# First full version of the pipelined macaron kernel (expert FFN, selective scan, expert FFN) on five hand-synchronised engines

A Trainium2 kernel in raw Bass, reviewed for correctness before it was run.

## The reference

~~~python
import numpy as np
import jax
import jax.numpy as jnp
def _softmax(x, axis=-1):
    return jax.nn.softmax(x, axis=axis)
def _gelu(x):
    return jax.nn.gelu(x, approximate=True)
def _silu(x):
    return jax.nn.silu(x)
def _sigmoid(x):
    return jax.nn.sigmoid(x)
def _layernorm(x, axis=-1, eps=1e-05):
    m = jnp.mean(x, axis=axis, keepdims=True)
    v = jnp.var(x, axis=axis, keepdims=True)
    return (x - m) / jnp.sqrt(v + eps)
def _scatter_add(tgt, idx, src, axis=0):
    return tgt.at[idx].add(src)
def _segment_sum(src, seg, n):
    return jax.ops.segment_sum(src, seg, n)
kernel_name = 'mk_macaron_d1_jaxref_r8_e6e42c'
def setup_inputs(seed: int=0):
    np.random.seed(seed)
    _w = jnp.asarray
    def _L0_attn_setup():
        import jax, jax.numpy as jnp
        import numpy as np
        H = 128
        D_IN = 256
        N = 16
        K = 4
        R = 128
        EPS = 1e-06
        def _rmsnorm(x, w):
            var = jnp.mean(jnp.square(x), axis=-1, keepdims=True)
            return x * jax.lax.rsqrt(var + EPS) * w
        def _selective_scan(x, dt, Bm, Cm, A_log, D_param):
            A = -jnp.exp(A_log)
            def step(h, inp):
                dt_t, B_t, C_t, x_t = inp
                dA = jnp.exp(dt_t[..., None] * A[None])
                h = dA * h + (dt_t * x_t)[..., None] * B_t[:, None, :]
                y = jnp.einsum('bdn,bn->bd', h, C_t)
                return (h, y)
            B_, L_, d = x.shape
            h0 = jnp.zeros((B_, d, A.shape[1]), jnp.float32)
            xs = (dt.swapaxes(0, 1), Bm.swapaxes(0, 1), Cm.swapaxes(0, 1), x.swapaxes(0, 1))
            _, ys = jax.lax.scan(step, h0, xs)
            return ys.swapaxes(0, 1) + D_param * x
        key = jax.random.key(seed)
        ks = jax.random.split(key, 12)
        B, L = (2, 256)
        s = lambda *sh: 1.0 / np.sqrt(sh[-1])
        inp = {'x': jax.random.normal(ks[0], (B, L, H), jnp.float32), 'norm_w': jnp.ones((H,), jnp.float32), 'in_proj_w': jax.random.normal(ks[1], (2 * D_IN, H), jnp.float32) * s(H), 'conv_w': jax.random.normal(ks[2], (D_IN, 1, K), jnp.float32) * s(K), 'conv_b': jnp.zeros((D_IN,), jnp.float32), 'x_proj_w': jax.random.normal(ks[3], (R + 2 * N, D_IN), jnp.float32) * s(D_IN), 'dt_proj_w': jax.random.normal(ks[4], (D_IN, R), jnp.float32) * D_IN ** (-0.5), 'dt_proj_b': jax.random.uniform(ks[5], (D_IN,), jnp.float32, 0.001, 0.1), 'A_log': jnp.log(jnp.broadcast_to(jnp.arange(1, N + 1, dtype=jnp.float32), (D_IN, N))), 'D_param': jnp.ones((D_IN,), jnp.float32), 'out_proj_w': jax.random.normal(ks[6], (H, D_IN), jnp.float32) * s(D_IN)}
        return inp
    _L0_attn_in = _L0_attn_setup()
    def _L0_ffn_setup():
        import jax, jax.numpy as jnp
        import numpy as np
        H = 128
        I = 128
        E = 8
        key = jax.random.key(seed)
        ks = jax.random.split(key, 8)
        s = 0.02
        x = jax.random.normal(ks[0], (4, 256, H), dtype=jnp.float32)
        Wg = jax.random.normal(ks[1], (H, E), dtype=jnp.float32) * s
        bg = jnp.zeros((E,), dtype=jnp.float32)
        W1 = jax.random.normal(ks[2], (E, H, I), dtype=jnp.float32) * s
        b1 = jnp.zeros((E, I), dtype=jnp.float32)
        W2 = jax.random.normal(ks[3], (E, I, H), dtype=jnp.float32) * s
        b2 = jnp.zeros((E, H), dtype=jnp.float32)
        return {'x': x, 'Wg': Wg, 'bg': bg, 'W1': W1, 'b1': b1, 'W2': W2, 'b2': b2}
    _L0_ffn_in = _L0_ffn_setup()
    _d = {'L0_attn_x': _L0_attn_in['x'], 'L0_attn_norm_w': _L0_attn_in['norm_w'], 'L0_attn_in_proj_w': _L0_attn_in['in_proj_w'], 'L0_attn_conv_w': _L0_attn_in['conv_w'], 'L0_attn_conv_b': _L0_attn_in['conv_b'], 'L0_attn_x_proj_w': _L0_attn_in['x_proj_w'], 'L0_attn_dt_proj_w': _L0_attn_in['dt_proj_w'], 'L0_attn_dt_proj_b': _L0_attn_in['dt_proj_b'], 'L0_attn_A_log': _L0_attn_in['A_log'], 'L0_attn_D_param': _L0_attn_in['D_param'], 'L0_attn_out_proj_w': _L0_attn_in['out_proj_w'], 'L0_ffn_Wg': _L0_ffn_in['Wg'], 'L0_ffn_bg': _L0_ffn_in['bg'], 'L0_ffn_W1': _L0_ffn_in['W1'], 'L0_ffn_b1': _L0_ffn_in['b1'], 'L0_ffn_W2': _L0_ffn_in['W2'], 'L0_ffn_b2': _L0_ffn_in['b2']}
    _x0 = _d['L0_attn_x']
    _d['L0_attn_x'] = jax.random.normal(jax.random.fold_in(jax.random.key(seed), 1), (32, 256, 128), dtype=_x0.dtype)
    del _x0
    return _d
def reference(L0_attn_x, L0_attn_norm_w, L0_attn_in_proj_w, L0_attn_conv_w, L0_attn_conv_b, L0_attn_x_proj_w, L0_attn_dt_proj_w, L0_attn_dt_proj_b, L0_attn_A_log, L0_attn_D_param, L0_attn_out_proj_w, L0_ffn_Wg, L0_ffn_bg, L0_ffn_W1, L0_ffn_b1, L0_ffn_W2, L0_ffn_b2):
    def _L0_attn_ref(x, norm_w, in_proj_w, conv_w, conv_b, x_proj_w, dt_proj_w, dt_proj_b, A_log, D_param, out_proj_w):
        import jax, jax.numpy as jnp
        import numpy as np
        H = 128
        D_IN = 256
        N = 16
        K = 4
        R = 128
        EPS = 1e-06
        def _rmsnorm(x, w):
            var = jnp.mean(jnp.square(x), axis=-1, keepdims=True)
            return x * jax.lax.rsqrt(var + EPS) * w
        def _selective_scan(x, dt, Bm, Cm, A_log, D_param):
            A = -jnp.exp(A_log)
            def step(h, inp):
                dt_t, B_t, C_t, x_t = inp
                dA = jnp.exp(dt_t[..., None] * A[None])
                h = dA * h + (dt_t * x_t)[..., None] * B_t[:, None, :]
                y = jnp.einsum('bdn,bn->bd', h, C_t)
                return (h, y)
            B_, L_, d = x.shape
            h0 = jnp.zeros((B_, d, A.shape[1]), jnp.float32)
            xs = (dt.swapaxes(0, 1), Bm.swapaxes(0, 1), Cm.swapaxes(0, 1), x.swapaxes(0, 1))
            _, ys = jax.lax.scan(step, h0, xs)
            return ys.swapaxes(0, 1) + D_param * x
        residual = x
        xn = _rmsnorm(x, norm_w)
        xz = xn @ in_proj_w.T
        x_path, z_path = jnp.split(xz, 2, axis=-1)
        xc = x_path.swapaxes(1, 2)
        xc = jax.lax.conv_general_dilated(xc, conv_w, window_strides=(1,), padding=[(K - 1, 0)], feature_group_count=D_IN, dimension_numbers=('NCH', 'OIH', 'NCH'))
        xc = xc + conv_b[None, :, None]
        x_path = jax.nn.silu(xc.swapaxes(1, 2))
        x_dbl = x_path @ x_proj_w.T
        dt_x, Bm, Cm = (x_dbl[..., :R], x_dbl[..., R:R + N], x_dbl[..., R + N:])
        dt = jax.nn.softplus(dt_x @ dt_proj_w.T + dt_proj_b)
        y = _selective_scan(x_path.astype(jnp.float32), dt.astype(jnp.float32), Bm.astype(jnp.float32), Cm.astype(jnp.float32), A_log.astype(jnp.float32), D_param.astype(jnp.float32))
        y = y.astype(x.dtype) * jax.nn.silu(z_path)
        return y @ out_proj_w.T + residual
    def _L0_ffn_ref(x, Wg, bg, W1, b1, W2, b2):
        import jax, jax.numpy as jnp
        import numpy as np
        H = 128
        I = 128
        E = 8
        B, S, Hd = x.shape
        xf = x.reshape(-1, Hd)
        logits = xf @ Wg + bg
        gates = jax.nn.softmax(logits, axis=-1)
        idx = jnp.argmax(gates, axis=-1)
        h = jax.nn.gelu(jnp.einsum('th,ehi->tei', xf, W1) + b1, approximate=False)
        y = jnp.einsum('tei,eih->teh', h, W2) + b2
        out = jnp.take_along_axis(y, idx[:, None, None], axis=1)[:, 0, :]
        return out.reshape(B, S, Hd)
    x = L0_attn_x
    x = x + 0.5 * _L0_ffn_ref(_layernorm(x, axis=-1), L0_ffn_Wg, L0_ffn_bg, L0_ffn_W1, L0_ffn_b1, L0_ffn_W2, L0_ffn_b2)
    x = x + _L0_attn_ref(_layernorm(x, axis=-1), L0_attn_norm_w, L0_attn_in_proj_w, L0_attn_conv_w, L0_attn_conv_b, L0_attn_x_proj_w, L0_attn_dt_proj_w, L0_attn_dt_proj_b, L0_attn_A_log, L0_attn_D_param, L0_attn_out_proj_w)
    x = x + 0.5 * _L0_ffn_ref(_layernorm(x, axis=-1), L0_ffn_Wg, L0_ffn_bg, L0_ffn_W1, L0_ffn_b1, L0_ffn_W2, L0_ffn_b2)
    return x
_drawn_inputs = setup_inputs
def setup_inputs(seed=0):
    import zlib
    import numpy as np
    out = dict(_drawn_inputs(seed))
    spreads = {'L0_attn_norm_w': (1.0, 0.2),
     'L0_attn_conv_b': (0.0, 0.1),
     'L0_attn_D_param': (1.0, 0.2),
     'L0_ffn_bg': (0.0, 0.1),
     'L0_ffn_b1': (0.0, 0.8),
     'L0_ffn_b2': (0.0, 0.1)}
    factors = {'L0_attn_dt_proj_b': 8.0, 'L0_ffn_W1': 2.864}
    for name, (base, spread) in spreads.items():
        noise = np.random.default_rng([zlib.crc32(name.encode()), seed]).standard_normal(out[name].shape)
        drawn = base * np.exp(spread * noise) if base else spread * noise
        out[name] = jnp.asarray(drawn.astype(out[name].dtype))
    for name, factor in factors.items():
        out[name] = (out[name] * factor).astype(out[name].dtype)
    return out
~~~

## The kernel

A first version; none has passed the check yet.

The kernel computes both half-weighted top-1 expert FFNs and the Mamba-style block for 16 chunks of 512 tokens, with X resident in SBUF. Each iteration overlaps work on chunks i-2 to i+3 across 16 slots: 16 scan states, 16 expert units, and 18 users of two shared PSUM banks. Steady-state iterations run in a two-body hardware loop whose semaphore targets are linear in the trip. Expert selection is a one-hot matmul that adds the bias or -1e30 before Gelu, and bf16 triples carry biases, B and C at nearly fp32 precision.

~~~python
from contextlib import ExitStack
import concourse.bass as bass
import numpy as np
from concourse import mybir
F32 = mybir.dt.float32
BF16 = mybir.dt.bfloat16
ALU = mybir.AluOpType
ACT = mybir.ActivationFunctionType
AX_X = mybir.AxisListType.X
P = 128
H = 128
L = 256
NTOK = 32 * L
CH = 2 * L
NB = CH // L
J = CH // P
NCH = NTOK // CH
DI = 256
HF = DI // P
N = 16
SLOTS = N
K = 4
R = 128
E = 8
BIG = 1.0e30
LN_EPS, RMS_EPS = 1e-5, 1e-6
FIRST, LAST = -3, NCH + 1
LOOP0, LOOP1 = 2, NCH - 4
G_SEQ = [("ln_p", 1, 1), ("out", 0, -1), ("x1", 1, 1), ("x0", 0, 1), ("z0", 0, 1), ("z1", 1, 1),
         ("dtx", 0, 1), ("bc", 1, 1), ("y_f1", 0, 2), ("dt0", 0, 1), ("dt1", 1, 1), ("y_f2", 0, -2),
         ("ln_f1", 1, 3), ("ln_f2", 0, -1), ("gate_f1", 1, 3), ("gate_f2", 0, -1),
         ("oh_f1", 1, 3), ("oh_f2", 0, -1)]
G_AT = {name: (bank, off) for name, bank, off in G_SEQ}
UNITS = [0, 2, 1, 2, 2, 2, 2, 1, 1, 2, 1, 0, 0, 0, 0, 0]
UNITS[8] += 2 * E - sum(UNITS)
FRONT = {0: 3, 1: -1}
EXPERT = {0: 2, 1: -2}
def g_uses(i, name):
    bank = G_AT[name][0]
    n = sum(0 <= k + off < NCH for k in range(FIRST, i) for _, b, off in G_SEQ if b == bank)
    for other, b, off in G_SEQ:
        if other == name:
            return n
        n += b == bank and 0 <= i + off < NCH
G_EACH = [sum(b == bank for _, b, _ in G_SEQ) for bank in range(2)]
class Iteration:
    def __init__(self, i0, turn=None):
        self.i0, self.turn = i0, turn
    def value(self, at_i0, each):
        return at_i0 if self.turn is None else at_i0 + 2 * each * self.turn
    def has(self, off):
        return 0 <= self.i0 + off < NCH
    def wait(self, eng, sem, off, each, k):
        n = each * (self.i0 + off) + k
        if n > 0:
            eng.wait_ge(sem, self.value(n, each))
    def wait_full(self, eng, g_full, name):
        bank = G_AT[name][0]
        eng.wait_ge(g_full[bank], self.value(g_uses(self.i0, name) + 1, G_EACH[bank]))
    def wait_read(self, eng, g_free, name):
        bank = G_AT[name][0]
        eng.wait_ge(g_free[bank], self.value(g_uses(self.i0, name) + 1, G_EACH[bank]))
    def wait_free(self, eng, g_free, name):
        bank, n = G_AT[name][0], g_uses(self.i0, name)
        if n > 0:
            eng.wait_ge(g_free[bank], self.value(n, G_EACH[bank]))
    def tiles(self, off, j=0, n=J):
        return bass.ds(self.value(J * (self.i0 + off) + j, J), n)
def schedule(eng, body):
    for i in range(FIRST, LOOP0):
        body(Iteration(i))
    with eng.Fori(0, (LOOP1 - LOOP0) // 2) as turn:
        body(Iteration(LOOP0, turn))
        body(Iteration(LOOP0 + 1, turn))
    for i in range(LOOP0 + (LOOP1 - LOOP0) // 2 * 2, LAST + 1):
        body(Iteration(i))
def slot_units(s):
    at = sum(UNITS[:s])
    return [(u // E, u % E) for u in range(at, at + UNITS[s])]
def macaron_kernel(nc, x, winT, wxT, wdtT, woT, norm_w, conv_w, conv_b, dt_b, a_log, d_param,
                   wg, bg, w1, b1, w2, b2, ident, rank, pick, diag, block, out):
    with ExitStack() as ctx:
        def sb(name, shape, dt=F32):
            return ctx.enter_context(nc.sbuf_tensor(name, shape, dt))
        def psum(name, shape):
            return ctx.enter_context(nc.psum_tensor(name, shape, F32))
        def sem(name):
            return ctx.enter_context(nc.semaphore(name))
        X = sb("X", [P, NCH * J, H])
        Win = sb("Win", [P, 2 * DI])
        Wx = sb("Wx", [P, HF, R])
        Wbc = sb("Wbc", [P, HF, 3 * 2 * N])
        Wdt = sb("Wdt", [P, DI])
        Wo = sb("Wo", [P, HF, H])
        Wn = sb("Wn", [P, 1])
        Wc = sb("Wc", [P, HF, K])
        Bc = sb("Bc", [P, HF])
        Bdt = sb("Bdt", [P, HF])
        A = sb("A", [P, HF, N])
        D = sb("D", [P, HF])
        Wg = sb("Wg", [P, E])
        Bg = sb("Bg", [P, J * E])
        W1 = sb("W1", [P, E, P])
        W2 = sb("W2", [P, E, H])
        b_part = sb("b_part", [3 * E, 2, P], BF16)
        Lm = sb("Lm", [3 * E, E, P], BF16)
        Id = sb("Id", [P, P])
        Idb = sb("Idb", [P, P], BF16)
        Rank = sb("Rank", [P, J * E])
        Pick = sb("Pick", [3 * 2 * N, 2 * N, P], BF16)
        ticket = sb("ticket", [P, 2])
        eps = sb("eps", [P, 2, J])
        half = sb("half", [P, 2 * J])
        stat = sb("stat", [P, 3, J, 6])
        mv = sb("mv", [P, 3, J, 2])
        vt = sb("vt", [P, 3, J])
        rstd = sb("rstd", [P, 3, J])
        rms = sb("rms", [P, 2, J])
        xn = sb("xn", [P, 2, J, H])
        xnT = sb("xnT", [P, 2, CH])
        xrT = sb("xrT", [P, CH])
        lg = sb("lg", [P, 2, J, E])
        eq = sb("eq", [P, 2, J, E])
        mx = sb("mx", [P, 2, 2, J])
        oh = sb("oh", [P, 2, J, 3, E], BF16)
        ohT = sb("ohT", [3 * E, 2, CH], BF16)
        hs = sb("hs", [P, 2, CH])
        yT = sb("yT", [P, CH])
        xp = sb("xp", [P, HF, NB, K - 1 + L])
        xs = sb("xs", [P, 2, HF, NB, L])
        zs = sb("zs", [P, 2, HF, CH])
        T3 = sb("T3", [3 * 2 * N, 2, CH], BF16)
        sp = sb("sp", [P, HF, CH])
        dt = sb("dt", [P, HF, NB, L])
        dtx = sb("dtx", [P, 2, HF, CH])
        dA = sb("dA", [P, N, HF, NB, L])
        hb = sb("hb", [P, 4, HF, CH])
        pair = sb("pair", [P, 2, HF, CH])
        y2 = sb("y2", [P, HF, CH])
        set_buf = [hb[0:3 * E, k].rearrange("p h t -> p (h t)") for k in range(3)]
        Diag = set_buf[0].rearrange("p (e i) -> p e i", e=E)
        Block = set_buf[1].rearrange("p (e i) -> p e i", e=E)
        b_raw = set_buf[2][:, 0:2 * P].rearrange("p (n i) -> p n i", n=2)
        b_rest = set_buf[2][:, 2 * P:4 * P].rearrange("p (n i) -> p n i", n=2)
        xr = sp[:, 0, :].rearrange("p (j h) -> p j h", j=J)
        xn_p = sp[:, 1, :].rearrange("p (j h) -> p j h", j=J)
        dxs = y2[:, 0, :]
        t_rest = y2[0:3 * 2 * N, 1, :]
        G = [psum(f"G{b}", [P, CH]) for b in range(2)]
        PH = psum("PH", [P, CH])
        PY = psum("PY", [P, CH])
        PB = psum("PB", [P, CH])
        PC = psum("PC", [P, CH])
        Y = psum("Y", [P, HF, CH])
        Gb = [g[:, :].bitcast(BF16) for g in G]
        weights_in = sem("weights_in")
        zeroed = sem("zeroed")
        set_up = sem("set_up")
        a_exp = sem("a_exp")
        x_in = sem("x_in")
        x_final = sem("x_final")
        x_out = sem("x_out")
        g_full = [sem(f"g{b}_full") for b in range(2)]
        g_free = [sem(f"g{b}_free") for b in range(2)]
        names = ["f1", "f2", "p"]
        stats = [sem(f"stats_{w}") for w in names]
        moments = [sem(f"moments_{w}") for w in names]
        pool_ln = [sem(f"pool_ln_{w}") for w in names]
        scale_ready = [sem(f"scale_{w}") for w in names]
        normed = [sem(f"normed_{w}") for w in names]
        rms_normed = sem("rms_normed")
        residual = sem("residual")
        gate = [sem(f"gate_{w}") for w in names[:2]]
        pre_act = [sem(f"pre_act_{w}") for w in names[:2]]
        gelu = [sem(f"gelu_{w}") for w in names[:2]]
        w2_done = [sem(f"w2_done_{w}") for w in names[:2]]
        y_copied = [sem(f"y_copied_{w}") for w in names[:2]]
        conv = sem("conv")
        silu_x = sem("silu_x")
        t_part = sem("t_part")
        t_ready = sem("t_ready")
        relu = sem("relu")
        soft = sem("soft")
        dt_ready = sem("dt_ready")
        dtx_ready = sem("dtx_ready")
        decay = sem("decay")
        b_full = sem("b_full")
        c_full = sem("c_full")
        bx = sem("bx")
        scan = sem("scan")
        prod = sem("prod")
        paired = sem("paired")
        summed = sem("summed")
        yd = sem("yd")
        gated = sem("gated")
        loads = [(Win[:, :], winT), (Wx[:, :, :], wxT[:, 0:R].rearrange("(k p) m -> p k m", p=P)),
                 *[(Wbc[:, :, 2 * N * r:2 * N * (r + 1)], wxT[:, R:R + 2 * N].rearrange("(k p) m -> p k m", p=P))
                   for r in range(3)],
                 (Wdt[:, :], wdtT), (Wo[:, :, :], woT.rearrange("(k p) m -> p k m", p=P)),
                 (Wn[:, :], norm_w), (Wc[:, :, :], conv_w.rearrange("(k p) m -> p k m", p=P)),
                 (Bc[:, :], conv_b), (Bdt[:, :], dt_b),
                 (A[:, :, :], a_log.rearrange("(k p) m -> p k m", p=P)), (D[:, :], d_param),
                 (Wg[:, :], wg), (Bg[:, :], bg),
                 (W1[:, :, :], w1.rearrange("e h i -> h e i")), (W2[:, :, :], w2.rearrange("e i h -> i e h")),
                 *[(b_raw[E * r:E * (r + 1), n, :], b) for r in range(3) for n, b in enumerate((b1, b2))],
                 (Diag[:, :, :], diag), (Block[:, :, :], block), (Id[:, :], ident),
                 (Rank[:, :], rank), (Pick[:, :, :], pick)]
        N_ZERO = 7
        N_SET = 8
        blk = ctx.enter_context(nc.Block())
        @blk.sync
        def _(sp_):
            for dst, src in loads:
                sp_.dma_start(dst, src).then_inc(weights_in, 16)
            xd = x.rearrange("(t p) h -> p t h", p=P)
            od = out.rearrange("(t p) h -> p t h", p=P)
            sp_.dma_start(X[:, 0:J, :], xd[:, 0:J, :]).then_inc(x_in, 16)
            with sp_.Fori(1, NCH) as c:
                sp_.wait_ge(x_in, 16 * c)
                sp_.dma_start(X[:, bass.ds(J * c, J), :], xd[:, bass.ds(J * c, J), :]).then_inc(x_in, 16)
            with sp_.Fori(0, NCH) as c:
                sp_.wait_ge(x_in, 16 * NCH)
                sp_.wait_ge(x_final, c + 1)
                sp_.dma_start(od[:, bass.ds(J * c, J), :], X[:, bass.ds(J * c, J), :]).then_inc(x_out, 16)
            sp_.wait_ge(x_out, 16 * NCH)
        @blk.tensor
        def _(pe):
            pe.wait_ge(set_up, N_SET)
            pe.wait_ge(weights_in, 16 * len(loads))
            def transposes(it, name, src):
                b = G_AT[name][0]
                it.wait_free(pe, g_free, name)
                for j in range(J):
                    last = nc.tensor.transpose(G[b][:, P * j:P * (j + 1)], src(j), Id[:, :])
                last.then_inc(g_full[b], 1)
            def product(it, name, rows, terms, wait=True):
                b = G_AT[name][0]
                it.wait_free(pe, g_free, name)
                for k, (lhsT, rhs) in enumerate(terms):
                    last = nc.tensor.matmul(G[b][0:rows, :], lhsT, rhs, start=k == 0, stop=k == len(terms) - 1)
                last.then_inc(g_full[b], 1)
            def first_product(it, w, e):
                off = EXPERT[w]
                if e == 0:
                    pass
                    oh_use = f"oh_f{w + 1}"
                    before = Iteration(it.i0 - 1, it.turn)
                    before.wait_read(pe, g_free, oh_use)
                    if w == 1 and it.has(EXPERT[0]):
                        it.wait(pe, gelu[0], EXPERT[0], E, E)
                else:
                    it.wait(pe, gelu[w], off, E, e)
                nc.tensor.matmul(PH[:, :], Lm[:, e, :], ohT[:, w, :], start=True, stop=False)
                nc.tensor.matmul(PH[:, :], W1[:, e, :], xnT[:, w, :], start=False, stop=True) \
                    .then_inc(pre_act[w], 1)
            def second_product(it, w, e):
                off = EXPERT[w]
                it.wait(pe, gelu[w], off, E, e + 1)
                if e == 0:
                    if w == 0:
                        it.wait(pe, y_copied[1], -3, 1, 1)
                    elif it.i0 + 2 < NCH:
                        it.wait(pe, y_copied[0], 2, 1, 1)
                    else:
                        pe.wait_ge(y_copied[0], NCH)
                    nc.tensor.matmul(PY[:, :], b_part[:, 1, :], ohT[:, w, :], start=True, stop=False)
                nc.tensor.matmul(PY[:, :], W2[:, e, :], hs[:, e % 2, :], start=False, stop=e == E - 1) \
                    .then_inc(w2_done[w], 1)
            def y_transposes(it, w):
                it.wait(pe, y_copied[w], EXPERT[w], 1, 1)
                transposes(it, f"y_f{w + 1}", lambda j: yT[:, P * j:P * (j + 1)])
            def broadcast_b(it, off, n):
                c = (it.i0 + off) % 2
                if n == 0:
                    it.wait(pe, t_ready, off, 1, 1)
                it.wait(pe, bx, off, N, n)
                nc.tensor.matmul(PB[:, :], Pick[:, n, :], T3[:, c, :], start=True, stop=True).then_inc(b_full, 1)
            def broadcast_c(it, n):
                it.wait(pe, prod, 0, N, n)
                nc.tensor.matmul(PC[:, :], Pick[:, N + n, :], T3[:, it.i0 % 2, :], start=True, stop=True) \
                    .then_inc(c_full, 1)
            def sum_pair(it, off, q):
                if q == 0:
                    it.wait(pe, yd, off, HF, 0)
                it.wait(pe, paired, off, N // 2, q + 1)
                for h in range(HF):
                    last = nc.tensor.matmul(Y[:, h, :], Id[:, :], pair[:, q % 2, h, :],
                                            start=q == 0, stop=q == N // 2 - 1)
                last.then_inc(summed, 1)
            def body(it):
                waiting = []
                for s in range(SLOTS):
                    if it.has(0):
                        broadcast_c(it, s)
                        if s < N - 1:
                            broadcast_b(it, 0, s + 1)
                    if s == N - 1 and it.has(1):
                        broadcast_b(it, 1, 0)
                    for w, e in slot_units(s):
                        if it.has(EXPERT[w]):
                            first_product(it, w, e)
                            waiting.append((w, e))
                        while len(waiting) > 1:
                            second_product(it, *waiting.pop(0))
                    if not slot_units(s) or (0, E - 1) in waiting and not it.has(EXPERT[1]):
                        while waiting:
                            second_product(it, *waiting.pop(0))
                    if s == 1 and it.has(-1):
                        sum_pair(it, -1, N // 2 - 1)
                    if s % 2 and s > 1 and it.has(0):
                        sum_pair(it, 0, (s - 3) // 2)
                    c = (it.i0 + 1) % 2
                    if s == 2 and it.has(1):
                        it.wait(pe, rms_normed, 1, 1, 1)
                        transposes(it, "ln_p", lambda j: xr[:, j, :])
                    if s == 3 and it.has(-1):
                        it.wait(pe, gated, -1, 1, 1)
                        it.wait_free(pe, g_free, "out")
                        for j in range(J):
                            for h in range(HF):
                                last = nc.tensor.matmul(G[0][:, P * j:P * (j + 1)], y2[:, h, P * j:P * (j + 1)],
                                                        Wo[:, h, :], start=h == 0, stop=h == HF - 1)
                        last.then_inc(g_full[0], 1)
                    if s == 3 and it.has(1):
                        it.wait_read(pe, g_free, "ln_p")
                        product(it, "x1", P, [(Win[:, P:2 * P], xrT[:, :])])
                    if s == 4 and it.has(1):
                        product(it, "x0", P, [(Win[:, 0:P], xrT[:, :])])
                    if s == 5 and it.has(1):
                        product(it, "z0", P, [(Win[:, 2 * P:3 * P], xrT[:, :])])
                        product(it, "z1", P, [(Win[:, 3 * P:4 * P], xrT[:, :])])
                    if s == 8 and it.has(1):
                        it.wait(pe, silu_x, 1, 1, 1)
                        xsc = xs[:, c].rearrange("p h b l -> p h (b l)")
                        product(it, "dtx", P, [(Wx[:, h, :], xsc[:, h, :]) for h in range(HF)])
                        product(it, "bc", 3 * 2 * N, [(Wbc[:, h, :], xsc[:, h, :]) for h in range(HF)])
                    if s == 9 and it.has(2):
                        y_transposes(it, 0)
                    if s == 9 and it.has(1):
                        it.wait_read(pe, g_free, "dtx")
                        for h in range(HF):
                            product(it, f"dt{h}", P, [(Wdt[:, P * h:P * (h + 1)], dxs[:, :])])
                    if s == 11 and it.has(-2):
                        y_transposes(it, 1)
                    for w in range(2):
                        if s == 12 and it.has(FRONT[w]):
                            it.wait(pe, normed[w], FRONT[w], 1, 1)
                            transposes(it, f"ln_f{w + 1}", lambda j: xn[:, w, j, :])
                    for w in range(2):
                        if s == 13 and it.has(FRONT[w]):
                            name = f"gate_f{w + 1}"
                            b = G_AT[name][0]
                            it.wait_read(pe, g_free, f"ln_f{w + 1}")
                            for j in range(J):
                                last = nc.tensor.matmul(G[b][:, E * j:E * (j + 1)], xnT[:, w, P * j:P * (j + 1)],
                                                        Wg[:, :], start=True, stop=True)
                            last.then_inc(g_full[b], 1)
                    for w in range(2):
                        if s == 15 and it.has(FRONT[w]):
                            name = f"oh_f{w + 1}"
                            b = G_AT[name][0]
                            it.wait(pe, gate[w], FRONT[w], 5, 5)
                            it.wait_free(pe, g_free, name)
                            for j in range(J):
                                last = nc.tensor.transpose(Gb[b][0:3 * E, P * j:P * (j + 1)],
                                                           oh[:, w, j].rearrange("p r e -> p (r e)"), Idb[:, :])
                            last.then_inc(g_full[b], 1)
            schedule(pe, body)
        @blk.scalar
        def _(act):
            act.wait_ge(weights_in, 16 * len(loads))
            nc.scalar.activation(A[:, :, :], A[:, :, :], ACT.Exp).then_inc(a_exp, 1)
            act.wait_ge(set_up, N_SET)
            act.wait_ge(zeroed, N_ZERO)
            def copy_out(it, name, dst, rows=P):
                b = G_AT[name][0]
                it.wait_full(act, g_full, name)
                nc.scalar.copy(dst, G[b][0:rows, :]).then_inc(g_free[b], 1)
            def y_copy(it, w):
                off = EXPERT[w]
                it.wait(act, w2_done[w], off, E, E)
                if w == 1 and it.has(2):
                    it.wait_full(act, g_full, "y_f1")
                if w == 0 and it.has(-3):
                    Iteration(it.i0 - 1, it.turn).wait_full(act, g_full, "y_f2")
                if w == 1 and not it.has(2) and it.has(-3):
                    Iteration(it.i0 - 1, it.turn).wait_full(act, g_full, "y_f2")
                if w == 0 and not it.has(-3) and it.has(1):
                    Iteration(it.i0 - 1, it.turn).wait_full(act, g_full, "y_f1")
                nc.scalar.copy(yT[:, :], PY[:, :]).then_inc(y_copied[w], 1)
            def decays(it, states):
                for n in states:
                    it.wait(act, scan, 0, N, n + 1)
                    for h in range(HF):
                        nc.scalar.activation(dA[:, n, h, :, 1:L], dt[:, h, :, 1:L], ACT.Exp,
                                             scale=A[:, h, n:n + 1]).then_inc(decay, 1)
            def body(it):
                c = (it.i0 + 1) % 2
                for s in range(SLOTS):
                    for w, e in slot_units(s):
                        if it.has(EXPERT[w]):
                            if e >= 2:
                                it.wait(act, w2_done[w], EXPERT[w], E, e - 1)
                            it.wait(act, pre_act[w], EXPERT[w], E, e + 1)
                            nc.scalar.activation(hs[:, e % 2, :], PH[:, :], ACT.Gelu).then_inc(gelu[w], 1)
                            if w == 1 and e == 1 and it.has(EXPERT[0]):
                                y_copy(it, 0)
                    if s == 7 and it.has(EXPERT[0]) and not it.has(EXPERT[1]):
                        y_copy(it, 0)
                    if s == 2 and it.has(1):
                        copy_out(it, "ln_p", xrT[:, :])
                    if it.has(1) and s in (3, 4):
                        h = 4 - s
                        b = h
                        it.wait(act, conv, 1, 2 * (K - 1), 0)
                        it.wait(act, yd, -1, HF, HF)
                        it.wait_full(act, g_full, f"x{h}")
                        src = G[b][:, :].rearrange("p (b l) -> p b l", b=NB)
                        nc.scalar.copy(xp[:, h, :, K - 1:K - 1 + L], src)
                        nc.scalar.activation(xs[:, c, h], src, ACT.Identity, scale=Wc[:, h, K - 1:K],
                                             bias=Bc[:, h:h + 1]).then_inc(g_free[b], 1)
                    if s == 7 and it.has(1):
                        it.wait(act, gated, -1, 1, 1)
                        for h in range(HF):
                            it.wait_full(act, g_full, f"z{h}")
                            nc.scalar.activation(zs[:, c, h, :], G[h][:, :], ACT.Silu).then_inc(g_free[h], 1)
                        it.wait(act, conv, 1, 2 * (K - 1), 2 * (K - 1))
                        nc.scalar.activation(xs[:, c], xs[:, c], ACT.Silu).then_inc(silu_x, 1)
                    if s == 8 and it.has(1):
                        if it.has(-1):
                            it.wait_full(act, g_full, "out")
                        copy_out(it, "dtx", dxs[:, :])
                        it.wait(act, prod, -1, N, N)
                        it.wait_full(act, g_full, "bc")
                        nc.scalar.copy(T3[:, c, :], G[1][0:3 * 2 * N, :]).then_inc(t_part, 1)
                        it.wait_read(act, g_free, "bc")
                        nc.scalar.copy(T3[0:2 * 2 * N, c, :], t_rest[0:2 * 2 * N, :]).then_inc(t_part, 1)
                    if s == 10 and it.has(1):
                        it.wait(act, residual, 1, 1, 1)
                        for h in range(HF):
                            it.wait(act, relu, 1, HF, h + 1)
                            nc.scalar.activation(sp[:, h, :], G[h][:, :], ACT.Abs, bias=Bdt[:, h:h + 1]) \
                                .then_inc(g_free[h], 1)
                    if s == 11 and it.has(EXPERT[1]):
                        y_copy(it, 1)
                    if s == 11 and it.has(1):
                        for h in range(HF):
                            it.wait_read(act, g_free, f"dt{h}")
                        nc.scalar.activation(sp[:, :, :], sp[:, :, :], ACT.Exp, scale=-1.0).then_inc(soft, 1)
                        it.wait(act, soft, 1, 2, 1)
                        nc.scalar.activation(sp[:, :, :], sp[:, :, :], ACT.Ln, bias=1.0).then_inc(soft, 1)
                    for w in range(2):
                        if s == 12 and it.has(FRONT[w]):
                            copy_out(it, f"ln_f{w + 1}", xnT[:, w, :])
                    if s == 13 and it.has(1):
                        it.wait(act, dt_ready, 1, 1, 1)
                    if it.has(1) and s >= 13:
                        decays(it, {13: range(0, 5), 14: range(5, 10), 15: range(10, N)}[s])
            schedule(act, body)
        @blk.vector
        def _(dve):
            nc.vector.memset(dA[:, :, :, :, 0:1], 0.0).then_inc(zeroed, 1)
            nc.vector.memset(xp[:, :, :, 0:K - 1], 0.0).then_inc(zeroed, 1)
            nc.vector.memset(half[:, :], -0.5).then_inc(zeroed, 1)
            nc.vector.memset(eps[:, 0], LN_EPS).then_inc(zeroed, 1)
            nc.vector.memset(eps[:, 1], RMS_EPS).then_inc(zeroed, 1)
            nc.vector.memset(ticket[:, 0:1], 0.0).then_inc(zeroed, 1)
            dve.wait_ge(weights_in, 16 * len(loads))
            nc.vector.tensor_copy(Idb[:, :], Id[:, :]).then_inc(zeroed, 1)
            dve.wait_ge(a_exp, 1)
            nc.vector.tensor_scalar(A[:, :, :], A[:, :, :], -1.0, None, ALU.mult).then_inc(set_up, 1)
            nc.vector.tensor_scalar(Win[:, :], Win[:, :], Wn[:, 0:1], None, ALU.mult).then_inc(set_up, 1)
            nc.vector.tensor_copy(b_part[:, :, :], b_raw[:, :, :]).then_inc(set_up, 1)
            dve.wait_ge(set_up, 3)
            nc.vector.tensor_tensor(b_rest[0:2 * E], b_raw[0:2 * E], b_part[0:2 * E], ALU.subtract).then_inc(set_up, 1)
            dve.wait_ge(set_up, 4)
            nc.vector.tensor_copy(b_part[0:2 * E], b_rest[0:2 * E]).then_inc(set_up, 1)
            dve.wait_ge(set_up, 5)
            nc.vector.tensor_tensor(b_part[0:E], b_rest[0:E], b_part[0:E], ALU.subtract).then_inc(set_up, 1)
            dve.wait_ge(set_up, 6)
            nc.vector.tensor_tensor(Diag[:, :, :], Diag[:, :, :],
                                    b_part[:, 0:1, :].broadcast_to([3 * E, E, P]), ALU.mult).then_inc(set_up, 1)
            dve.wait_ge(set_up, 7)
            nc.vector.tensor_tensor(Lm[:, :, :], Diag[:, :, :], Block[:, :, :], ALU.add).then_inc(set_up, 1)
            dve.wait_ge(set_up, N_SET)
            dve.wait_ge(zeroed, N_ZERO)
            def norm_stats(it, w, off):
                if w == 0:
                    dve.wait_ge(set_up, N_SET)
                    it.wait(dve, x_in, off, 16, 16)
                for j in range(J):
                    last = nc.vector.bn_stats(stat[:, w, j, :], X[:, it.tiles(off, j, 1), :])
                last.then_inc(stats[w], 1)
                it.wait(dve, stats[w], off, 1, 1)
                it.wait(dve, scale_ready[w], off, 1, 0)
                nc.vector.tensor_copy(ticket[:, 1:2], ticket[:, 0:1])
                for j in range(J):
                    last = nc.vector.bn_aggr(mv[:, w, j, :], stat[:, w, j, :])
                last.then_inc(moments[w], 1)
            def normalize(it, w, off, dst, scale, done):
                for j in range(J):
                    last = nc.vector.tensor_scalar(dst[:, j:j + 1, :], X[:, it.tiles(off, j, 1), :],
                                                   mv[:, w, j, 0:1], scale[:, j:j + 1], ALU.subtract, ALU.mult)
                last.then_inc(done, 1)
            def state_bx(it, off, n):
                c = (it.i0 + off) % 2
                if n == 0:
                    it.wait(dve, dtx_ready, off, 1, 1)
                it.wait(dve, b_full, off, N, n + 1)
                it.wait(dve, paired, off, N // 2, (n - 4) // 2 + 1)
                nc.vector.tensor_tensor(hb[:, n % 4], dtx[:, c], PB[:, None, :].broadcast_to([P, HF, CH]),
                                        ALU.mult).then_inc(bx, 1)
            def state_scan(it, n):
                it.wait(dve, decay, 0, HF * N, HF * (n + 1))
                it.wait(dve, bx, 0, N, n + 1)
                h = hb[:, n % 4].rearrange("p h t -> p (h t)")
                nc.vector.tensor_tensor_scan(h, dA[:, n].rearrange("p h b l -> p (h b l)"), h, 0.0,
                                             ALU.mult, ALU.add).then_inc(scan, 1)
            def state_prod(it, n):
                it.wait(dve, c_full, 0, N, n + 1)
                it.wait(dve, scan, 0, N, n + 1)
                nc.vector.tensor_tensor(hb[:, n % 4], hb[:, n % 4], PC[:, None, :].broadcast_to([P, HF, CH]),
                                        ALU.mult).then_inc(prod, 1)
            def convolve(it, k):
                c = (it.i0 + 1) % 2
                for h in (1, 0):
                    if k == 0:
                        it.wait_read(dve, g_free, f"x{h}")
                    else:
                        it.wait(dve, conv, 1, 2 * (K - 1), 2 * k - h)
                    nc.vector.scalar_tensor_tensor(xs[:, c, h], xp[:, h, :, k:k + L], Wc[:, h, k:k + 1],
                                                   xs[:, c, h], ALU.mult, ALU.add).then_inc(conv, 1)
            def one_hot(it, w):
                off, name = FRONT[w], f"gate_f{w + 1}"
                b = G_AT[name][0]
                it.wait_full(dve, g_full, name)
                nc.vector.tensor_tensor(lg[:, w].rearrange("p j e -> p (j e)"), G[b][:, 0:J * E], Bg[:, :],
                                        ALU.add).then_inc(g_free[b], 1)
                it.wait_read(dve, g_free, name)
                nc.vector.tensor_reduce(mx[:, w, 0], lg[:, w], AX_X, ALU.max).then_inc(gate[w], 1)
                it.wait(dve, gate[w], off, 5, 1)
                nc.vector.tensor_tensor(eq[:, w], lg[:, w], mx[:, w, 0, :, None].broadcast_to([P, J, E]),
                                        ALU.is_ge).then_inc(gate[w], 1)
                it.wait(dve, gate[w], off, 5, 2)
                nc.vector.tensor_tensor(eq[:, w], eq[:, w], Rank[:, :].rearrange("p (j e) -> p j e", j=J),
                                        ALU.mult).then_inc(gate[w], 1)
                it.wait(dve, gate[w], off, 5, 3)
                nc.vector.tensor_reduce(mx[:, w, 1], eq[:, w], AX_X, ALU.max).then_inc(gate[w], 1)
                it.wait(dve, gate[w], off, 5, 4)
                nc.vector.tensor_tensor(oh[:, w], eq[:, w, :, None, :].broadcast_to([P, J, 3, E]),
                                        mx[:, w, 1, :, None, None].broadcast_to([P, J, 3, E]),
                                        ALU.is_equal).then_inc(gate[w], 1)
            def one_hot_out(it, w):
                name = f"oh_f{w + 1}"
                b = G_AT[name][0]
                it.wait_full(dve, g_full, name)
                nc.vector.tensor_copy(ohT[:, w, :], Gb[b][0:3 * E, 0:CH]).then_inc(g_free[b], 1)
            def add_to_x(it, name, off, scale):
                b = G_AT[name][0]
                it.wait_full(dve, g_full, name)
                xc = X[:, it.tiles(off), :]
                nc.vector.scalar_tensor_tensor(xc, G[b][:, :].rearrange("p (j h) -> p j h", j=J), scale, xc,
                                               ALU.mult, ALU.add).then_inc(g_free[b], 1)
            def body(it):
                c = (it.i0 + 1) % 2
                for s in range(SLOTS):
                    if it.has(0):
                        state_scan(it, s)
                        if s < N - 1:
                            state_bx(it, 0, s + 1)
                        state_prod(it, s)
                    if s == 0 and it.has(1):
                        dve.wait_ge(set_up, N_SET)
                        Iteration(it.i0 - 1, it.turn).wait_read(dve, g_free, "y_f1")
                        norm_stats(it, 2, 1)
                    if s == 1 and it.has(1):
                        it.wait(dve, scale_ready[2], 1, 1, 1)
                        normalize(it, 2, 1, xr, rms[:, 1], rms_normed)
                        normalize(it, 2, 1, xn_p, rstd[:, 2], normed[2])
                    if s == 2 and it.has(-1):
                        it.wait(dve, summed, -1, N // 2, N // 2)
                        cc = (it.i0 - 1) % 2
                        for h in range(HF):
                            nc.vector.scalar_tensor_tensor(
                                y2[:, h, :], xs[:, cc, h].rearrange("p b l -> p (b l)"), D[:, h:h + 1], Y[:, h, :],
                                ALU.mult, ALU.add).then_inc(yd, 1)
                    if s == 4 and it.has(-1):
                        it.wait(dve, residual, -1, 1, 1)
                        add_to_x(it, "out", -1, 1.0)
                    if s in (5, 6) and it.has(1):
                        for k in {5: (0, 1), 6: (2,)}[s]:
                            convolve(it, k)
                    if s == 8 and it.has(1):
                        it.wait(dve, t_part, 1, 2, 1)
                        nc.vector.tensor_tensor(t_rest[:, :], G[1][0:3 * 2 * N, :], T3[:, c, :],
                                                ALU.subtract).then_inc(g_free[1], 1)
                        it.wait(dve, t_part, 1, 2, 2)
                        nc.vector.tensor_tensor(T3[0:2 * N, c, :], t_rest[0:2 * N, :], T3[0:2 * N, c, :],
                                                ALU.subtract).then_inc(t_ready, 1)
                    if s == 9 and it.has(2):
                        add_to_x(it, "y_f1", 2, 0.5)
                    if s == 9 and it.has(3):
                        norm_stats(it, 0, 3)
                    if s == 10 and it.has(1):
                        it.wait(dve, decay, 0, HF * N, HF * N)
                        for h in range(HF):
                            it.wait_full(dve, g_full, f"dt{h}")
                            nc.vector.tensor_scalar(dt[:, h].rearrange("p b l -> p (b l)"), G[h][:, :],
                                                    Bdt[:, h:h + 1], 0.0, ALU.add, ALU.max).then_inc(relu, 1)
                    if s == 10 and it.has(-1):
                        dve.wait_ge(set_up, N_SET)
                        it.wait_read(dve, g_free, "out")
                        norm_stats(it, 1, -1)
                    if s == 11:
                        for w in range(2):
                            if it.has(FRONT[w]):
                                it.wait(dve, scale_ready[w], FRONT[w], 1, 1)
                                normalize(it, w, FRONT[w], xn[:, w], rstd[:, w], normed[w])
                    if s == 12 and it.has(-2):
                        b = G_AT["y_f2"][0]
                        it.wait_full(dve, g_full, "y_f2")
                        add_to_x(it, "y_f2", -2, 0.5)
                    if s == 13 and it.has(-2):
                        it.wait_read(dve, g_free, "y_f2")
                        dve.sem_inc(x_final, 1)
                    if s == 14:
                        for w in range(2):
                            if it.has(FRONT[w]):
                                one_hot(it, w)
                    if s == N - 1:
                        for w in range(2):
                            if it.has(FRONT[w]):
                                one_hot_out(it, w)
                        if it.has(1):
                            state_bx(it, 1, 0)
            schedule(dve, body)
        @blk.gpsimd
        def _(pool):
            pool.wait_ge(zeroed, N_ZERO)
            def inverse_root(it, w, off):
                m = 5 if w == 2 else 1
                it.wait(pool, moments[w], off, 1, 1)
                nc.gpsimd.tensor_tensor(vt[:, w, :], mv[:, w, :, 1], eps[:, 0], ALU.add).then_inc(pool_ln[w], 1)
                it.wait(pool, pool_ln[w], off, m, 1)
                it.wait(pool, normed[w], off, 1, 0)
                last = nc.gpsimd.tensor_tensor(rstd[:, w, :], vt[:, w, :], half[:, 0:J], ALU.pow)
                if w < 2:
                    last.then_inc(scale_ready[w], 1)
                    return
                last.then_inc(pool_ln[w], 1)
                it.wait(pool, pool_ln[w], off, m, 2)
                nc.gpsimd.tensor_tensor(vt[:, w, :], rstd[:, w, :], rstd[:, w, :], ALU.mult).then_inc(pool_ln[w], 1)
                it.wait(pool, pool_ln[w], off, m, 3)
                nc.gpsimd.tensor_tensor(vt[:, w, :], vt[:, w, :], mv[:, w, :, 1], ALU.mult).then_inc(pool_ln[w], 1)
                it.wait(pool, pool_ln[w], off, m, 4)
                nc.gpsimd.tensor_tensor(vt[:, w, :], vt[:, w, :], eps[:, 1], ALU.add).then_inc(pool_ln[w], 1)
                it.wait(pool, pool_ln[w], off, m, 5)
                nc.gpsimd.tensor_tensor(rms[:, 0], vt[:, w, :], half[:, 0:J], ALU.pow).then_inc(rms_root, 1)
                it.wait(pool, rms_root, off, 1, 1)
                nc.gpsimd.tensor_tensor(rms[:, 1], rms[:, 0], rstd[:, w, :], ALU.mult).then_inc(scale_ready[w], 1)
            def add_pair(it, off, q):
                it.wait(pool, prod, off, N, 2 * q + 2)
                it.wait(pool, summed, off, N // 2, q - 1)
                a = 2 * q % 4
                nc.gpsimd.tensor_tensor(pair[:, q % 2], hb[:, a], hb[:, a + 1], ALU.add).then_inc(paired, 1)
            def body(it):
                c = (it.i0 + 1) % 2
                for s in range(SLOTS):
                    if s == 0 and it.has(-1):
                        add_pair(it, -1, N // 2 - 1)
                    if s % 2 == 0 and s > 0 and it.has(0):
                        add_pair(it, 0, s // 2 - 1)
                    if s == 0 and it.has(1):
                        inverse_root(it, 2, 1)
                    if s == 1 and it.has(1):
                        it.wait(pool, normed[2], 1, 1, 1)
                        xc = X[:, it.tiles(1), :]
                        nc.gpsimd.tensor_tensor(xc, xc, xn_p, ALU.add).then_inc(residual, 1)
                    if s == 2 and it.has(-1):
                        cc = (it.i0 - 1) % 2
                        it.wait(pool, yd, -1, HF, HF)
                        nc.gpsimd.tensor_tensor(y2[:, :, :], y2[:, :, :], zs[:, cc], ALU.mult).then_inc(gated, 1)
                    if s == 9 and it.has(3):
                        inverse_root(it, 0, 3)
                    if s == 10 and it.has(-1):
                        inverse_root(it, 1, -1)
                    if s == 12 and it.has(1):
                        it.wait(pool, soft, 1, 2, 2)
                        d = dt[:, :, :, :].rearrange("p h b l -> p h (b l)")
                        nc.gpsimd.tensor_tensor(d, d, sp[:, :, :], ALU.add).then_inc(dt_ready, 1)
                        it.wait(pool, dt_ready, 1, 1, 1)
                        it.wait(pool, bx, -1, N, N)
                        nc.gpsimd.tensor_tensor(dtx[:, c], d, xs[:, c].rearrange("p h b l -> p h (b l)"),
                                                ALU.mult).then_inc(dtx_ready, 1)
            rms_root = ctx.enter_context(nc.semaphore("rms_root"))
            schedule(pool, body)
def kernel(**inputs):
    import concourse.bacc as _bacc
    import ml_dtypes as _ml
    from concourse.bass_utils import run_bass_kernel_spmd as _run
    v = {k: np.asarray(a) for k, a in inputs.items()}
    flat = np.ascontiguousarray
    x = v["L0_attn_x"]
    def halves(a):
        return flat(a.reshape(HF, P).T)
    rank = np.tile(np.arange(E, 0, -1, dtype=np.float32), (P, J))
    pick = np.zeros((3, 2 * N, 2 * N, P), _ml.bfloat16)
    diag = np.zeros((3, E, E, P), np.float32)
    block = np.zeros((3, E, E, P), np.float32)
    for n in range(2 * N):
        pick[:, n, n, :] = 1.0
    for e in range(E):
        diag[:, e, e, :] = 1.0
        block[2, e, :, :] = -BIG
        block[2, e, e, :] = 0.0
    arrays = {
        "x": flat(x.reshape(NTOK, H)),
        "winT": flat(v["L0_attn_in_proj_w"].T), "wxT": flat(v["L0_attn_x_proj_w"].T),
        "wdtT": flat(v["L0_attn_dt_proj_w"].T), "woT": flat(v["L0_attn_out_proj_w"].T),
        "norm_w": flat(v["L0_attn_norm_w"].reshape(P, 1)),
        "conv_w": flat(v["L0_attn_conv_w"].reshape(DI, K)), "conv_b": halves(v["L0_attn_conv_b"]),
        "dt_b": halves(v["L0_attn_dt_proj_b"]), "a_log": flat(v["L0_attn_A_log"]),
        "d_param": halves(v["L0_attn_D_param"]),
        "wg": flat(v["L0_ffn_Wg"]), "bg": flat(np.tile(v["L0_ffn_bg"], (P, J))),
        "w1": flat(v["L0_ffn_W1"]), "b1": flat(v["L0_ffn_b1"]),
        "w2": flat(v["L0_ffn_W2"]), "b2": flat(v["L0_ffn_b2"]),
        "ident": np.eye(P, dtype=np.float32), "rank": rank,
        "pick": pick.reshape(3 * 2 * N, 2 * N, P), "diag": diag.reshape(3 * E, E, P),
        "block": block.reshape(3 * E, E, P),
    }
    nc = _bacc.Bacc("TRN2", target_bir_lowering=False, num_devices=1)
    args = [nc.dram_tensor(f"in_{k}", a.shape, mybir.dt.from_np(a.dtype), kind="ExternalInput").ap()
            for k, a in arrays.items()]
    out = nc.dram_tensor("out_0", (NTOK, H), F32, kind="ExternalOutput").ap()
    macaron_kernel(nc, *args, out)
    r = _run(nc, [{f"in_{k}": a for k, a in arrays.items()}], core_ids=[0])
    return r.results[0]["out_0"].reshape(x.shape)
~~~

## The check

The check is the build for the chip, then a run in the instruction-level simulator with its race detector on. The run must end, and the outputs must be finite and agree with the reference within bounds. The ways it can end:

A. it passes
B. a data race: two accesses to the same memory (SBUF, PSUM or DRAM) that nothing orders, a PSUM bank conflict among them
C. a semaphore race: a wait that different increments can meet, or an increment or clear that is not ordered with a wait and can change what the wait sees
D. deadlock or hang: instructions wait on each other for ever, whether the build finds the cycle, the simulator stops, or the run times out
E. NaN or inf turns up in an output or on the way
F. wrong values: finite, but they differ from the reference by more than the check allows
G. a read of memory that was never written or still holds another tile's data, or an access out of bounds
H. the build refuses the kernel: no space, an operand or instruction that the hardware rules do not allow, or a check of the builder such as low-precision accumulation
I. the chip stops the program with an error

## The review, before the run

**1. Loop-generated waits (least trusted).** `schedule` unrolls i=-3..1, loops i0=2,3 for five turns (i=2..11), then unrolls 12..17. All offsets from -2 to 3 are active throughout the loop. Only offset -3 is judged wrongly at i0=2, where `has(-3)` is false on every turn and `it.wait(pe, y_copied[1], -3, 1, 1)` gives n=0 and vanishes. Two hazards follow at i=4,6,8,10.
- PY: PE already waited for that `y_copied[1]` in `y_transposes(it, 1)` at slot 11 of the previous iteration. Ordered.
- yT: `y_copy(it, 0)` waits for the old `y_f1` instead of `y_f2`. At i=4, `y_f2` of iteration 3 is count 37 on `g_full[0]`. ACT already waited for 38 when copying `ln_f2` at slot 12 of iteration 3. Ordered.

`Iteration(it.i0 - 1, it.turn)` at i0=2 starts from iteration 1, which lacks `y_f2`. `g_uses(1,"y_f1")` is 15, so turn 1 computes 35 where the true count is 34. The wait asks for 36, the following `dt0`, already issued and freed by ACT at slot 10 of iteration 3. It is too strong but cannot hang. The `oh_f1` and `oh_f2` targets are exact.

**2. Banks G0 and G1.** PE's order matches `G_SEQ`, with 10 and 8 uses per iteration. Every use waits until the preceding one is freed, so increments of `g_free` from ACT and DVE never compete. DVE and ACT both read the `bc` and `dt` results, serialised by `t_part` and `relu`.

**3. PH, PY, hs.** Units fill slots 1–10, and `second_product` lags by one.
- `first_product(1,0)` waits for all eight `gelu[0]`.
- The next `first_product(0,0)` follows the flushed `second_product(1,7)`, which waited for `gelu[1]`.
- For e<2, hs reuse has no `w2_done` wait. The pre-activation matmul follows the old reader on PE, and the Trainium skill's TensorE page says matmuls complete in program order.
- `second_product(1,0)` waits for `y_copied[0]`. ACT makes that copy after Gelu (1,1), whose `first_product` PE issues earlier. No cycle.

**4. Scan ring.** For n=0,1 `state_bx` waits for 8c-1 pairs and for n=2,3 for 8c, exactly the pairs that last read those hb slots. `add_pair` waits for `summed` q-1, which frees `pair[q % 2]`. PB, PC and Y wait for `bx`, `prod` and `yd`. dA is overwritten only after its `scan`, and its zeroed column resets the state at each batch.

**5. Aliases.**
- sp holds xr and xn_p, then the softplus terms. ACT waits for `ln_p` and `residual`; DVE rewrites it only after `dtx_ready`.
- y2 holds dxs and t_rest. ACT waits for the `out` product first, and DVE's t_rest follows through `t_part`.
- The set-up views of hb are finished at `set_up` 8.

**6. Same-engine dependences.** DVE conv (`2 * k - h`), gate 1–5, moments, Pool `pool_ln` with m=5 or 1, and ACT `soft` all wait for their own producers.

**7. Deadlock.** For the current chunk's `broadcast_b` and `broadcast_c`, PE slot s from 1 to 15 needs only DVE's state work of slot s-1, which precedes DVE's other work there. The slot 3, 4, 6, 8, 9, 11, 12 and 15 handshakes were followed without a cycle. In the tail, `x_final` reaches 16 at i=17.

**8. Space and operands.** PSUM is exactly 8 banks. SBUF sums to 211,988 bytes per partition, about 212,160 at 32-byte padding. The Trainium skill's SBUF page gives about 208 KiB usable (212,992). It fits narrowly. No DVE instruction takes two PSUM inputs, and Pool touches none.

**9. Numerics and first reads.** Unselected experts see about -1e30, so Gelu gives zero, finite. Softplus is relu + ln(1+exp(-|u|)). The RMS scale uses var·rstd². The residual adds LN(x), as the reference does. Rank reproduces first-index argmax. Conv padding, T3's 96 rows, ohT's 24 rows and dA's first column are written before use.

Remaining doubt: builder acceptance of Pool `ALU.pow`, the thin SBUF margin, and dependences ordered only transitively.

Chances: A 72%, B 9%, C 2%, D 4%, E 2%, F 3%, G 2%, H 5%, I 1%.

Forecast: A

## The result

The version passed the check.

## Why

The pass shows that the build accepts the kernel, that the race detector finds nothing, that the run ends and that the values agree. No variant with a wait removed is shown. The orderings below come from the code, and every slip named is not run.

**The wait lost in the loop.** `schedule` runs i=2..11 as bodies with i0=2 and i0=3. At i0=2, `it.wait(pe, y_copied[1], -3, 1, 1)` computes n=0 and emits nothing, on all five turns. At i=4, 6, 8 and 10 a real earlier copy out of PY exists. PE already waited for it at slot 11 of the previous iteration, in `it.wait(pe, y_copied[w], EXPERT[w], 1, 1)` with w=1.

The test `it.has(-3)` fails there too, so `y_copy(it, 0)` does not wait for the `y_f2` transposes that read yT. At i=4 that use is number 37 on `g_full[0]`. ACT has already waited for 38 to copy `ln_f2` at slot 12 of iteration 3, and PE raises the counts in order. Each turn adds 20 to both numbers. A second wait covers it too: ACT's wait for `x0` at slot 4 of iteration 4 asks for 42, before the copy at slot 6.

**The body that borrows iteration 1.** `Iteration(it.i0 - 1, it.turn)` at i0=2 counts from iteration 1, which has no `y_f2`. On turn 1 it asks for 36, where `y_f1` of iteration 3 is use 35. Use 36 is `dt0`, freed by ACT at slot 10 of iteration 3. The target is one too high but always reachable. By the code, even a target one too low would be covered here: before these waits ACT has already waited for 38 or more on `g_full[0]`, and DVE for 39 on `g_free[0]` (`gate_f2`, slot 14 of iteration 3).

**PY between the two experts.** PE issues `first_product(1,1)` before `second_product(1,0)`, which waits for `y_copied[0]`. ACT makes that copy after Gelu (1,1): `if w == 1 and e == 1 and it.has(EXPERT[0])`. With `e == 2` there, ACT would wait for a product that PE issues only after the copy, and both would stop.

**The hb ring.** `(n - 4) // 2 + 1` gives -1, -1, 0, 0 for n=0..3. The waits are therefore 8c-1 for slots 0 and 1, and 8c for slots 2 and 3. Those are the pairs that last read the slots. A truncating division would give -1, 0, 0, 1 and ask too much at n=1 and n=3.

**Accumulation in G[0].** The `out` product puts four groups into one bank, with `for j in range(J)` outside `for h in range(HF)`. Each `start` clears the written-bits of the whole bank, but no earlier group is still open. With the loops exchanged, the h=1 matmul would overwrite most partial sums instead of adding to them.

**Output.** `dve.sem_inc(x_final, 1)` follows no instruction's completion by itself. `it.wait_read(dve, g_free, "y_f2")` stands before it, and DVE's last addition to X raises that count. Without the wait, the store could read X before the addition lands.

**Space and numerics.** SBUF sums to 211,988 bytes of about 212,800, and the build accepted it. B and C are split as high, middle and rest in T3, and Pick sums the three parts in fp32. Gelu of about -1e30 came out usable, since the outputs were finite and within bounds.

The evidence does not settle how close the values come to the bounds, or which of the other waits are redundant.

## On a chip

A simulator pass leaves open the accuracy of the Exp, Gelu, Silu and Ln tables on the chip, here through 256-step scans, and whether every engine pair stays apart on each PSUM bank at real timing. The first rests on the Trainium skill's page "ScalarE: Activation LUTs", which gives measured errors of up to 165 ULP for exp. The second rests on the semaphores in the code; no chip run is shown.

## The review in hindsight

The review was right. The deciding step is its section 1: it found the wait that vanishes at i0=2, asked what later turns need, and closed each hazard with another wait (slot 11 on PE, count 38 against 37 on ACT). Calling the borrowed target of 36 "too strong but cannot hang" was also correct, because it named the producer of the 36th increment and saw that it comes earlier.

Two places went unexamined. The `sem_inc` on `x_final` rests on the `wait_read` before it, and the review counts only its final value. The `out` product has four accumulation groups in one bank, and the j-outside-h order that keeps them correct is not mentioned. Section 7 says its handshakes "were followed without a cycle" without placing most waiters and producers.

The doubts about Pool `ALU.pow` and the thin SBUF margin were fairly kept open, and the build settled both.

## What to carry to other kernels

When one traced body serves many loop trips, evaluate every build-time test and every skipped wait at the traced index, then ask whether later trips need it; if one is lost, find the other wait that orders the same pair. For a semaphore target that is too high, name the producer of the extra increment and check that it does not depend on the waiter. Before a bare sequencer increment, look for a wait on the completion of the last write. Where several accumulation groups share a PSUM bank, check that each ends before the next one starts.
